# A change to a kernel

A Trainium2 kernel in raw Bass. Each change is traced through the code before it is run; then its result is given, and at the end why.

## The inputs

From the reference program:

~~~python
kernel_name = 'mk_macaron_d1_jaxref_r8_f1ea65'
~~~

The reference program's inputs, by name, type and shape:

~~~text
L0_attn_x: float32 [16, 512, 128]
L0_attn_w_q: float32 [128, 1024]
L0_attn_w_k: float32 [128, 1024]
L0_attn_w_v: float32 [128, 1024]
L0_attn_w_proj: float32 [1024, 128]
L0_attn_b_proj: float32 [128]
L0_attn_ln_gamma: float32 [128]
L0_attn_ln_beta: float32 [128]
L0_ffn_w_gate: float32 [352, 128]
L0_ffn_w_up: float32 [352, 128]
L0_ffn_w_down: float32 [128, 352]
~~~

## The kernel

This version passes the check below. Parts that the changes do not touch are left out, as marked.

~~~python
from contextlib import ExitStack
import concourse.bass as bass
from concourse import mybir
F32 = mybir.dt.float32
F32R = mybir.dt.float32r
ALU = mybir.AluOpType
ACT = mybir.ActivationFunctionType
AX = mybir.AxisListType
B, S, D = 16, 512, 128
NH, HD = 16, 64
PAIRS = NH // 2
NP = B * PAIRS
FF = 352
T = S // 128
# ... lines 15 to 26 left out
    def sb(self, name, shape, dt=F32):
        return self.ctx.enter_context(self.nc.sbuf_tensor(name, shape, dt))
    def ps(self, name, shape):
        return self.ctx.enter_context(self.nc.psum_tensor(name, shape, F32))
    def sem(self, name):
        return self.ctx.enter_context(self.nc.semaphore(name))
# ... lines 33 to 36 left out
def there(n, count):
    return not isinstance(n, int) or 0 <= n < count
def wait(eng, sem, count):
    if not isinstance(count, int) or count > 0:
        eng.wait_ge(sem, count)
class FirstLayer:
# ... lines 43 to 47 left out
    turn_h, down, add = (10, 12, 14, 15), 16, 17
    mom, scale, apply, turn_xm, xf, y0, beta = 18, 19, 20, 21, 22, 22, 32
class LastLayer:
    lead = -1
    mom, scale, apply, gamma = 14, 16, 17, 18
# ... lines 53 to 56 left out
    turn_h, down, add = (49, 50, 51, 52), 54, 55
def batch_at(layer, slot, b, t):
    c = b + layer.lead - slot // 32
    return [c] if slot % 32 == t and 0 <= c < B else []
# ... lines 61 to 64 left out
def half(n):
    return slice(64 * n, 64 * n + 64)
def tiles(ap):
    return ap.rearrange("p (t d) -> p t d", t=T)
def each_tile(ap):
    return ap[:, :].rearrange("p (o d) -> p o d", o=1).broadcast_to([128, T, D])
class Norm:
# ... lines 72 to 85 left out
    def moments(self, nc, dve, c, src):
        v = nc.vector
        for t in range(T):
            ins = v.bn_stats(self.stats[:, t, :], src[:, t * D:(t + 1) * D])
        ins.then_inc(self.s_stats, 1)
        dve.wait_ge(self.s_stats, c + 1)
        v.scalar_tensor_tensor(self.mean[:, :], self.stats[:, :, 1], -1.0, self.stats[:, :, 4], ALU.mult, ALU.subtract)
        for t in range(T):
            ins = v.bn_aggr(self.mv[:, t, :], self.stats[:, t, :])
        ins.then_inc(self.s_mom, 1)
        dve.wait_ge(self.s_mom, c + 1)
        v.tensor_scalar(self.mean[:, :], self.mean[:, :], 0.5, None, ALU.mult)
        v.tensor_scalar(self.var[:, :], self.mv[:, :, 1], self.eps, None, ALU.add).then_inc(self.s_var, 1)
    def scales(self, nc, pool, neg_half, c):
        g = nc.gpsimd
        pool.wait_ge(self.s_var, c + 1)
        g.tensor_tensor(self.rstd[:, :], self.var[:, :], neg_half[:, 0:T], ALU.pow).then_inc(self.s_rstd, 1)
        pool.wait_ge(self.s_rstd, c + 1)
        g.tensor_tensor(self.off[:, :], self.mean[:, :], self.rstd[:, :], ALU.mult).then_inc(self.s_off, 1)
    def apply(self, nc, act, c, dst, src):
        act.wait_ge(self.s_off, c + 1)
        for t in range(T):
            ins = nc.scalar.activation(dst[:, t * D:(t + 1) * D], src[:, t * D:(t + 1) * D], ACT.Identity,
                                       scale=self.rstd[:, t:t + 1], bias=self.off[:, t:t + 1])
        ins.then_inc(self.s_out, 1)
class Quant:
    def __init__(self, mem, name, n):
        self.amax, self.scale, self.tie, self.inv = (
            mem.sb(f"{name}_{k}", [128, n]) for k in ("amax", "scale", "tie", "inv"))
# ... lines 115 to 122 left out
    def maxima(self, nc, dve, c, val, b):
# ... lines 124 to 127 left out
        v.tensor_scalar(self.scale[:, b], self.amax[:, b], -SIXTH, -1e-12, ALU.mult, ALU.min).then_inc(self.s_scales, 1)
        dve.wait_ge(self.s_scales, c + 1)
        v.reciprocal(self.inv[:, b], self.tie[:, b]).then_inc(self.s_inv, 1)
    def divide(self, nc, pool, c, val, b):
        pool.wait_ge(self.s_inv, c + 1)
        nc.gpsimd.tensor_tensor(blocks(val), blocks(val), per_block(self.inv[:, b], b.stop - b.start),
                                ALU.mult).then_inc(self.s_scaled, 1)
    def magics(self, nc, act, c, magic, val):
        act.wait_ge(self.s_scaled, c + 1)
        nc.scalar.activation(magic, val, ACT.Abs, scale=STEPS).then_inc(self.s_magic, 1)
    def round(self, nc, dve, c, magic, val):
        dve.wait_ge(self.s_magic, c + 1)
        nc.vector.scalar_tensor_tensor(val, magic, LEAST, val, ALU.max, ALU.add).then_inc(self.s_added, 1)
        dve.wait_ge(self.s_added, c + 1)
        nc.vector.scalar_tensor_tensor(val, magic, LEAST, val, ALU.max, ALU.subtract).then_inc(self.s_grid, 1)
    def rescale(self, nc, pool, c, val, b):
        pool.wait_ge(self.s_grid, c + 1)
        nc.gpsimd.tensor_tensor(blocks(val), blocks(val), per_block(self.scale[:, b], b.stop - b.start),
                                ALU.mult).then_inc(self.s_quant, 1)
class Ffn:
# ... lines 148 to 154 stand in the diff
        self.hqT = mem.sb(f"{name}hqT", [128, FT, S])
        self.pF = mem.ps(f"{name}pF", [128, S])
        self.qx = Quant(mem, f"{name}qx", T * XB)
        self.qh = Quant(mem, f"{name}qh", T * HB)
        self.s_xqT_ps = mem.sem(f"{name}s_xqT_ps")
        self.s_xqT = mem.sem(f"{name}s_xqT")
# ... lines 161 to 178 left out
    def pe_turn(self, dst, src):
        return self.nc.tensor.transpose(dst, src, self.ident[:, :])
    def pe_x(self, pe, c):
        pe.wait_ge(self.qx.s_quant, c + 1)
        for t in range(T):
            ins = self.pe_turn(self.pF[:, t * D:(t + 1) * D], self.xn[:, t * D:(t + 1) * D])
        ins.then_inc(self.s_xqT_ps, 1)
    def pe_gate(self, pe, c, k):
# ... lines 187 to 190 left out
        for n in range(2):
            ins = self.nc.tensor.matmul(self.bank(c, k)[half(n), 0:FF], self.xqT[:, k * 128 + 64 * n:k * 128 + 64 * n + 64],
                                        self.wguT[:, 0, 0:FF], start=True, stop=True)
        ins.then_inc(self.s_gate, 1)
    def pe_up(self, pe, c, k):
# ... lines 196 to 201 left out
        for n in range(2):
            ins = self.nc.tensor.matmul(self.bank(c, k)[half(n), 0:FF], self.xqT[:, k * 128 + 64 * n:k * 128 + 64 * n + 64],
                                        self.wguT[:, 1, 0:FF], start=True, stop=True)
        ins.then_inc(self.s_up, 1)
    def pe_h(self, pe, c, k):
# ... lines 207 to 212 left out
        row = self.row(k)
        for ch in range(FT):
            f0 = min(ch * 128, FF - 128)
            ins = self.nc.tensor.transpose(self.pF[:, ch * 128:(ch + 1) * 128], row[:, f0:f0 + 128], self.ident[:, :])
        ins.then_inc(self.s_hT_ps, 1)
    def pe_down(self, pe, c):
        pe.wait_ge(self.s_hT, 4 * c + 4)
        for t in range(T):
            for ch in range(FT):
                for n in range(2):
                    ins = self.nc.tensor.matmul(self.pF[half(n), t * D:(t + 1) * D],
                                                self.hqT[:, ch, t * 128 + 64 * n:t * 128 + 64 * n + 64],
                                                self.wdT[:, ch, :], start=ch == 0, stop=ch == FT - 1)
        ins.then_inc(self.s_down, 1)
    def act_x(self, act, c):
        act.wait_ge(self.s_xqT_ps, c + 1)
        self.nc.scalar.activation(self.xqT[:, :], self.pF[:, :], ACT.Copy).then_inc(self.s_xqT, 1)
    def act_tanh(self, act, c, k):
        act.wait_ge(self.s_gate, 4 * c + k + 1)
        self.nc.scalar.activation(self.row(k), self.bank(c, k)[:, 0:FF], ACT.Tanh, scale=0.5).then_inc(self.s_tanh, 1)
    def act_h(self, act, c, k):
        act.wait_ge(self.s_hT_ps, 4 * c + k + 1)
        self.nc.scalar.activation(self.hqT[:, :, k * 128:(k + 1) * 128],
                                  self.pF[:, 0:FP].rearrange("p (c k) -> p c k", c=FT), ACT.Copy).then_inc(self.s_hT, 1)
# ... lines 237 to 240 left out
    def dve_silu(self, dve, c, k):
        dve.wait_ge(self.s_tanh, 4 * c + k + 1)
        self.nc.vector.scalar_tensor_tensor(self.row(k), self.row(k), 1.0, self.bank(c, k)[:, 0:FF],
                                            ALU.add, ALU.mult).then_inc(self.s_silu, 1)
    def dve_h(self, dve, c, k):
        dve.wait_ge(self.s_up, 4 * c + k + 1)
        self.nc.vector.scalar_tensor_tensor(self.row(k), self.row(k), 0.5, self.bank(c, k)[:, 0:FF],
                                            ALU.mult, ALU.mult).then_inc(self.s_h, 1)
# ... lines 249 to 265 left out
def make_program(nc, x_in, w_q, w_k, w_v, w_proj, b_proj, gamma_in, beta_in, w_gate, w_up, w_down, out):
    v, a, g, pe_ = nc.vector, nc.scalar, nc.gpsimd, nc.tensor
    x_g = x_in.rearrange("b (t p) d -> b p t d", p=128)
    out_g = out.rearrange("b (t p) d -> b p t d", p=128)
    KT = S // 128
    GP = 4
    ROUNDS = KT * (NP // GP)
    SCALE = float(HD) ** -0.5
    NW = FT * FP
    def steps(eng, body):
# ... lines 276 to 290 stand in the diff
        neg_half = m.sb("neg_half", [128, T])
        gamma = m.sb("gamma", [128, D])
        beta = m.sb("beta", [128, D])
# ... lines 294 to 300 stand in the diff
        sel = m.sb("sel", [128, 2, 128], F32R)
        xin = m.sb("xin", [128, T * D])
# ... lines 303 to 318 stand in the diff
        REC = m.sb("REC", [128, 4, 4])
        RC = m.sb("RC", [128, 2, 4, 4], F32R)
        RROW = m.sb("RROW", [128, S], F32R)
        nmax = [m.sb(f"nmax{i}", [128, 2, KT], F32R) for i in range(2)]
        pS = m.ps("pS", [128, 2, S])
        pX = m.ps("pX", [128, 2, S])
        pO = m.ps("pO", [128, S])
        pM = m.ps("pM", [128, S])
        F = Ffn(nc, m, "F", ident, wguT, wdT, 0)
        L = Ffn(nc, m, "L", ident, wguT, wdT, 1)
        F.spare, F.alone = (F.pF, pO, pM, pS[:, 0, :]), 0
        L.spare, L.alone = (L.pF, pO, pM, pS[:, 0, :]), B - 1
        norm_x = Norm(m, "nx", 1e-5)
        norm_x1 = Norm(m, "nx1", 1e-5)
        norm_y = Norm(m, "ny", 1e-6)
        norm_x2 = Norm(m, "nx2", 1e-5)
        s_ident = m.sem("s_ident")
        s_const = m.sem("s_const")
# ... lines 337 to 342 stand in the diff
        s_one = m.sem("s_one")
        s_zero = m.sem("s_zero")
        s_ones = m.sem("s_ones")
        s_x = m.sem("s_x")
        s_x1 = m.sem("s_x1")
# ... lines 348 to 360 stand in the diff
        s_va = m.sem("s_va")
        s_qlo = m.sem("s_qlo")
        s_klo = m.sem("s_klo")
        s_xs = m.sem("s_xs")
        s_max = m.sem("s_max")
        s_sh = m.sem("s_sh")
# ... lines 367 to 370 left out
        s_ot = m.sem("s_ot")
        s_l = m.sem("s_l")
        s_lrow = m.sem("s_lrow")
        s_lc = m.sem("s_lc")
        s_rec = m.sem("s_rec")
        s_rhi = m.sem("s_rhi")
        s_rlo = m.sem("s_rlo")
        s_rrow = m.sem("s_rrow")
        s_rb = m.sem("s_rb")
# ... lines 380 to 385 stand in the diff
                wraw = L.h[:, 0:NW].rearrange("p (k f) -> p k f", k=3)
                sp.dma_start(tiles(xin[:, :]), x_g[0]).then_inc(s_x, 16)
                sp.wait_ge(s_pad, 1)
                for k, w in enumerate((w_gate, w_up)):
                    sp.dma_start(wraw[:, k, 0:256].rearrange("p (t d) -> p t d", t=2),
                                 w[0:256, :].rearrange("(t p) d -> p t d", p=128)).then_inc(s_wraw, 16)
# ... lines 392 to 399 stand in the diff
                sp.wait_ge(s_ones, 5)
                def body(b, p, bpar):
                    i = PAIRS * b + p
                    new = 1 - p % 2
                    if p % 2 == 1 and there(i - 2, NP):
                        sp.wait_ge(s_rlo, i // 2)
                        for j in range(4):
                            for hl in range(2):
                                r = 4 * hl + j
                                sp.dma_start(RROW[r:r + 1, :].bitcast(F32), RC[:, hl, j, :].bitcast(F32)).then_inc(s_rrow, 16)
                    if there(i + 1, NP):
                        sp.wait_ge(s_max, 4 * (i + 2))
                        for hd in range(2):
                            sp.dma_start(SH[new][64 * hd:64 * hd + 1, :].bitcast(F32),
                                         nmax[new][:, hd, :].bitcast(F32)).then_inc(s_sh, 16)
                    if p == 4 and there(b + 2, B) and there(b + 1, B):
                        sp.wait_ge(s_x1, b + 2)
                        sp.dma_start(tiles(xin[:, :]), x_g[b + 2]).then_inc(s_x, 16)
                    if p == 6 and there(b - 2, B):
                        sp.wait_ge(s_res, b - 1)
                        sp.dma_start(out_g[b - 2], tiles(X2[b % 2][:, :])).then_inc(s_out, 16)
                    if p % 2 == 0 and there(i - 1, NP):
                        sp.wait_ge(s_lrow, i // 2)
                        for j in range(4):
                            sp.dma_start(LC[:, j, :], LROW[32 * j:32 * j + 1, :]).then_inc(s_lc, 16)
                steps(sp, body)
                sp.wait_ge(s_out, 16 * B)
            @block.gpsimd
            def _(pool):
                g.memset(L.h[:, 0:NW], 0.0).then_inc(s_pad, 1)
# ... lines 430 to 434 left out
                g.memset(ones[:, :], 1.0).then_inc(s_one, 1)
                pool.wait_ge(s_one, 1)
# ... lines 437 to 442 left out
                def first_ffn(b, t):
                    for c, k in parts_at(FirstLayer, FirstLayer.divide_h, b, t):
                        F.pool_divide_h(pool, c, k)
                    for c, k in parts_at(FirstLayer, FirstLayer.rescale_h, b, t):
                        F.pool_rescale_h(pool, c, k)
                    for c in batch_at(FirstLayer, FirstLayer.scale, b, t):
                        norm_x1.scales(nc, pool, neg_half, c)
# ... lines 450 to 456 stand in the diff
                                        ALU.add).then_inc(s_x1b, 1)
                    for c in batch_at(FirstLayer, FirstLayer.scale_x, b, t):
                        if c > 0:
                            norm_x.scales(nc, pool, neg_half, c)
                    for c in batch_at(FirstLayer, FirstLayer.divide_x, b, t):
                        if c > 0:
# ... lines 463 to 466 left out
                def last_ffn(b, t):
                    for c, k in parts_at(LastLayer, LastLayer.divide_h, b, t):
                        L.pool_divide_h(pool, c, k)
                    for c, k in parts_at(LastLayer, LastLayer.rescale_h, b, t):
                        L.pool_rescale_h(pool, c, k)
                    for c in batch_at(LastLayer, LastLayer.scale, b, t):
                        norm_y.scales(nc, pool, neg_half, c)
# ... lines 474 to 483 stand in the diff
                        L.pool_divide_x(pool, c)
                    for c in batch_at(LastLayer, LastLayer.rescale_x, b, t):
                        L.pool_rescale_x(pool, c)
                def body(b, p, bpar):
                    i = PAIRS * b + p
                    par = p % 2
                    for s in range(KT):
                        if s == 0 and p % 2 == 1 and there(i - 2, NP):
                            pool.wait_ge(s_rec, i // 2)
                            wait(pool, s_rrow, 128 * (i // 2 - 1))
                            g.tensor_tensor(RC[:, 0, :, :], REC[:, :, :],
                                            ones[:, 0:16].rearrange("p (h t) -> p h t", h=4), ALU.mult).then_inc(s_rhi, 1)
                            pool.wait_ge(s_rhi, i // 2)
                            g.tensor_tensor(RC[:, 1, :, :], REC[:, :, :], RC[:, 0, :, :].bitcast(F32),
                                            ALU.subtract).then_inc(s_rlo, 1)
                        first_ffn(b, 4 * p + s)
                        last_ffn(b, 4 * p + s)
                        if s == 1 and there(i, NP):
                            pool.wait_ge(s_exp, 4 * i + 2)
                            wait(pool, s_l, (i - 3) // 2 + 1)
                            for hd in range(2):
                                ins = g.tensor_tensor(ES[i % 3][:, hd, :], E[0][:, hd, :], E[1][:, hd, :], ALU.add)
                            ins.then_inc(s_add, 1)
                        if s > 1 and there(i, NP):
                            pool.wait_ge(s_exp, 4 * i + s + 1)
                            pool.wait_ge(s_add, 3 * i + s - 1)
                            for hd in range(2):
                                ins = g.tensor_tensor(ES[i % 3][:, hd, :], ES[i % 3][:, hd, :], E[s][:, hd, :], ALU.add)
                            ins.then_inc(s_add, 1)
                steps(pool, body)
            @block.scalar
            def _(act):
# ... lines 516 to 518 left out
                for k in range(3):
                    act.wait_ge(s_wT_ps, k + 1)
                    src = (pO, pM, pX[:, 0, :])[k]
                    dst = wguT[:, k, :] if k < 2 else wdT[:, :, :].rearrange("p t d -> p (t d)")
                    a.activation(dst, src[:, 0:FP], ACT.Copy, scale=1.0 if k < 2 else 0.5).then_inc(s_wT, 1)
                def first_ffn_psum(b, t):
                    for c in batch_at(FirstLayer, FirstLayer.turn_x + 1, b, t):
                        F.act_x(act, c)
                    for c, k in parts_behind(FirstLayer, FirstLayer.gate, b, t):
                        F.act_tanh(act, c, k)
                    for c, k in parts_behind(FirstLayer, FirstLayer.turn_h, b, t):
# ... lines 530 to 536 stand in the diff
                    for c, k in parts_behind(LastLayer, LastLayer.gate, b, t):
                        L.act_tanh(act, c, k)
                    for c, k in parts_behind(LastLayer, LastLayer.turn_h, b, t):
                        L.act_h(act, c, k)
# ... lines 541 to 549 stand in the diff
                    for c in batch_at(FirstLayer, FirstLayer.magic_x, b, t):
                        if c > 0:
                            F.act_magic_x(act, c)
                def last_ffn(b, t):
# ... lines 554 to 560 stand in the diff
                        L.act_magic_x(act, c)
                def body(b, p, bpar):
                    i = PAIRS * b + p
                    for s in range(KT):
                        t = 4 * p + s
                        first_ffn_psum(b, t)
                        last_ffn_psum(b, t)
                        if there(i, NP):
                            act.wait_ge(s_scores, 4 * i + s + 1)
                            wait(act, s_pv, 4 * i - 3 + s)
                            wait(act, s_add, 3 * i - 2 + max(s - 1, 0))
# ... lines 572 to 591 stand in the diff
                        last_ffn(b, t)
                steps(act, body)
            @block.vector
            def _(dve):
                for i in range(2):
                    v.memset(SH[i][:, :].bitcast(F32), 0.0)
                v.memset(RROW[:, :].bitcast(F32), 0.0)
                v.memset(onesr[:, :].bitcast(F32), 1.0).then_inc(s_ones, 1)
# ... lines 600 to 602 left out
                for j in range(2):
                    for hd in range(2):
                        r = 2 * j + hd
                        v.tensor_tensor(sel[0:8, j, half(hd)], ident[0:8, r:r + 1].broadcast_to([8, 64]),
                                        ident[0:8, 4 + r:5 + r].broadcast_to([8, 64]), ALU.add).then_inc(s_ones, 1)
# ... lines 608 to 615 left out
                def maxima(x, px, t):
                    if there(x, NP):
                        dve.wait_ge(s_xs, 4 * x + t + 1)
                        if t == 0:
                            wait(dve, s_sh, 32 * (x - 1))
                        v.tensor_reduce(nmax[px % 2][:, :, t:t + 1], pX[:, :, :], AX.X, ALU.max,
                                        negate=True).then_inc(s_max, 1)
                def first_ffn_psum(b, t):
# ... lines 624 to 627 left out
                    for c in batch_at(FirstLayer, FirstLayer.add, b, t):
                        dve.wait_ge(F.s_down, c + 1)
                        v.tensor_tensor(X1[c % 3][:, :], F.pF[:, :], xin[:, :], ALU.add).then_inc(s_x1, 1)
                def last_ffn_psum(b, t):
                    for c, k in parts_behind(LastLayer, LastLayer.gate, b, t):
                        L.dve_silu(dve, c, k)
                    for c, k in parts_behind(LastLayer, LastLayer.up, b, t):
                        L.dve_h(dve, c, k)
                    for c in batch_at(LastLayer, LastLayer.add, b, t):
# ... lines 637 to 642 stand in the diff
                        F.dve_round_h(dve, c, k)
                    for c in batch_at(FirstLayer, FirstLayer.mom, b, t):
                        dve.wait_ge(s_x1, c + 1)
                        norm_x1.moments(nc, dve, c, X1[c % 3])
                    for c in batch_at(FirstLayer, FirstLayer.mom_x, b, t):
# ... lines 648 to 657 left out
                def last_ffn(b, t):
                    for c, k in parts_at(LastLayer, LastLayer.max_h, b, t):
                        L.dve_max_h(dve, c, k)
                    for c, k in parts_at(LastLayer, LastLayer.round_h, b, t):
                        L.dve_round_h(dve, c, k)
                    for c in batch_at(LastLayer, LastLayer.mom, b, t):
                        dve.wait_ge(s_yacc, PAIRS // 2 * (c + 1))
                        norm_y.moments(nc, dve, c, Yacc[c % 2])
# ... lines 666 to 676 stand in the diff
                    for c in batch_at(LastLayer, LastLayer.max_x, b, t):
                        dve.wait_ge(norm_x2.s_out, c + 1)
                        L.dve_max_x(dve, c)
                    for c in batch_at(LastLayer, LastLayer.round_x, b, t):
                        L.dve_round_x(dve, c)
                def body(b, p, bpar):
                    i = PAIRS * b + p
                    par = p % 2
                    for s in range(KT):
                        t = 4 * p + s
                        if s == 0 and p % 2 == 1 and there(i - 2, NP):
                            dve.wait_ge(s_lc, 64 * (i // 2))
                            v.reciprocal(REC[:, :, :], LC[:, :, :]).then_inc(s_rec, 1)
# ... lines 690 to 709 stand in the diff
                            dve.wait_ge(s_proj, (i - 3) // 2)
                            dve.wait_ge(s_y0, bo + 1)
                            wait(dve, s_yacc, (i - 5) // 2)
                            v.tensor_tensor(Yacc[yp][:, :], pX[:, 0, :], Yacc[yp][:, :], ALU.add).then_inc(s_yacc, 1)
                        first_ffn(b, t)
# ... lines 715 to 717 left out
            def _(pe):
                pe.wait_ge(s_ident, 3)
                pe.wait_ge(L.qh.s_quant, 1)
                for k in range(3):
                    dst = (pO, pM, pX[:, 0, :])[k]
# ... lines 723 to 732 stand in the diff
                    if kt == 0:
                        pe.wait_ge(s_qlo, i + 1)
# ... lines 735 to 741 stand in the diff
                            ins = pe_.matmul(pS[:, hd, :], lhs, qq[half(hd), :], start=n == 0, stop=n == 3)
                    ins.then_inc(s_scores, 1)
                def for_maxima(x, px, t):
                    if there(x, NP):
                        if t == 0:
# ... lines 747 to 753 stand in the diff
                        ins.then_inc(s_xs, 1)
                def times_v(i, p, kt):
                    if there(i, NP):
                        of, j = (p // GP) % 2, p % GP
                        if j == 0:
# ... lines 759 to 764 stand in the diff
                            ins = pe_.matmul(pO[half(hd), :], VA[of][:, kt, j * 128 + 64 * hd:j * 128 + 64 * hd + 64],
                                             E[kt][:, hd, :], start=kt == 0, stop=kt == KT - 1)
                        ins.then_inc(s_pv, 1)
# ... lines 768 to 774 stand in the diff
                            ins = pe_.matmul(pM[r:r + 32, :], ones[:, 0:32], ES[(i - 2 + j) % 3][:, hd, :], start=True, stop=True)
                    ins.then_inc(s_l, 1)
                def project(i, p):
                    po = (p - 5) % PAIRS
                    pe.wait_ge(s_norm, i - 3)
                    pe.wait_ge(s_max, 4 * min(i + 2, NP))
                    wait(pe, s_yacc, (i - 5) // 2)
                    for t in range(T):
                        for j in range(2):
                            for n in range(2):
                                ins = pe_.matmul(pX[half(n), 0, t * 128:(t + 1) * 128],
                                                 ON[j][:, t * 128 + 64 * n:t * 128 + 64 * n + 64], wp[:, po + j, :],
                                                 start=j == 0, stop=j == 1)
# ... lines 788 to 794 stand in the diff
                            pe.wait_ge(s_wT, 3)
                        F.pe_gate(pe, c, k)
                    for c, k in parts_at(FirstLayer, FirstLayer.up, b, t):
                        F.pe_up(pe, c, k)
                    for c, k in parts_at(FirstLayer, FirstLayer.turn_h, b, t):
                        F.pe_h(pe, c, k)
                    for c in batch_at(FirstLayer, FirstLayer.down, b, t):
                        F.pe_down(pe, c)
                    for c in batch_at(FirstLayer, FirstLayer.turn_xm, b, t):
# ... lines 804 to 810 stand in the diff
                        wait(pe, s_res, c)
                        L.pe_x(pe, c)
                    for c, k in parts_at(LastLayer, LastLayer.gate, b, t):
                        L.pe_gate(pe, c, k)
                    for c, k in parts_at(LastLayer, LastLayer.up, b, t):
                        L.pe_up(pe, c, k)
                    for c, k in parts_at(LastLayer, LastLayer.turn_h, b, t):
                        L.pe_h(pe, c, k)
                    for c in batch_at(LastLayer, LastLayer.down, b, t):
# ... lines 820 to 876 stand in the diff
        "L0_attn_ln_gamma", "L0_attn_ln_beta", "L0_ffn_w_gate", "L0_ffn_w_up", "L0_ffn_w_down"]
def kernel(**inputs):
    import numpy as _np
    import concourse.bacc as _bacc
    from concourse import mybir as _mybir
# ... lines 882 to 892 left out
~~~

## The check

Each version is built for the chip and then run in the instruction-level simulator with its race detector on. The run must end, and the outputs must be finite and agree with the reference within bounds. A version can fail by a data race, a semaphore race, a deadlock, NaN or inf, wrong values, a read of memory that it has not written, or a refusal by the build. The simulator fills memory that was never written with NaN and refuses most reads of bytes that still belong to an earlier tile. The race detector takes semaphore waits and drains, with what follows from them, as order. Queue order serves between TensorE's matmuls and transposes, except in the row-tile case below; on another engine it does not order a compute instruction's write after an earlier compute instruction's read, whatever the distance. It also counts as data races, when nothing orders them, two engines on one PSUM bank and 32-partition quadrant, reads included; two matmuls from different row tiles of one tiling mode into one bank and quadrant; and two Pool instructions in which different Q7 cores both read or both write the same 16 partitions, the cores being counted from each operand's start partition. A wait on an engine's compute instruction covers its earlier compute instructions. Most reads of SBUF or PSUM bytes last written under another tensor's name are refused, padding included.

## Change 1, to the kernel above

~~~diff
--- before.py
+++ after.py
@@ -148,7 +148,6 @@
     def __init__(self, nc, mem, name, ident, wguT, wdT, w0):
         self.nc, self.ident, self.wguT, self.wdT, self.w0 = nc, ident, wguT, wdT, w0
         self.xn = mem.sb(f"{name}xn", [128, T * D])
-        self.xm = mem.sb(f"{name}xm", [128, T * D])
         self.xqT = mem.sb(f"{name}xqT", [128, S])
         self.h = mem.sb(f"{name}h", [128, T * FF])
         self.mag = mem.sb(f"{name}mag", [128, T * FF])
@@ -276,15 +275,14 @@
         for b in range(-2, B + 2):
             for p in range(PAIRS):
                 body(b, p, b % 2)
+    def v_place(r):
+        c, k = r // 8, r % 8
+        p, s = ((-2, 0), (-1, 0), (0, 0), (0, 3), (1, 0), (2, 0), (3, 0), (4, 0))[k]
+        return PAIRS * c + p, 3 if c == 0 and k < 2 else s
     def rounds_at(i, s):
-        if s == 2:
-            return {-1: (0,), 0: (2,)}.get(i, ())
-        if s == 3:
-            return (1,) if i == -1 else (i + 3,) if 0 <= i < ROUNDS - 3 else ()
-        return ()
-    def round_place(i, p, bpar, r):
-        k = r if r < 4 else p + 3
-        return k % 4, (k // 4) % 2, (bpar if k < 8 else 1 - bpar) if k >= 3 else 0
+        return [r for r in range(max(i - 8, 0), min(i + 9, ROUNDS)) if v_place(r) == (i, s)]
+    def rounds_until(i, s):
+        return sum(v_place(r) <= (i, s) for r in range(ROUNDS))
     with ExitStack() as scope:
         m = Mem(nc, scope)
         ident = m.sb("ident", [128, 128])
@@ -294,7 +292,8 @@
         bproj = m.sb("bproj", [128, D])
         wguT = m.sb("wguT", [128, 2, FP])
         wdT = m.sb("wdT", [128, FT, D])
-        w_raw = m.sb("w_raw", [128, 3, NH * HD])
+        wv = m.sb("wv", [128, NH * HD])
+        W = [m.sb(f"W{k}", [128, 2, NH * HD], F32R) for k in ("hi", "lo")]
         wp = m.sb("wp", [128, PAIRS, D])
         ones = m.sb("ones", [128, 128])
         onesr = m.sb("onesr", [128, 128], F32R)
@@ -303,16 +302,17 @@
         X1 = [m.sb(f"X1{i}", [128, T * D]) for i in range(3)]
         Yacc = [m.sb(f"Yacc{i}", [128, T * D]) for i in range(2)]
         X2 = [m.sb(f"X2{i}", [128, T * D]) for i in range(2)]
-        xf = [m.sb(f"xf{i}", [128, S]) for i in range(2)]
-        QH = [m.sb(f"QH{i}", [128, S], F32R) for i in range(4)]
-        QL = [m.sb(f"QL{i}", [128, S], F32R) for i in range(4)]
-        KH = [m.sb(f"KH{i}", [128, S], F32R) for i in range(4)]
-        KL = [m.sb(f"KL{i}", [128, S], F32R) for i in range(4)]
+        xf = m.sb("xf", [128, S])
+        xs = [m.sb(f"xs{k}", [128, S], F32R) for k in ("hi", "lo")]
+        QH = [m.sb(f"QH{i}", [128, S], F32R) for i in range(3)]
+        QL = [m.sb(f"QL{i}", [128, S], F32R) for i in range(3)]
+        KH = [m.sb(f"KH{i}", [128, S], F32R) for i in range(3)]
+        KL = [m.sb(f"KL{i}", [128, S], F32R) for i in range(3)]
         SH = [m.sb(f"SH{i}", [128, S], F32R) for i in range(2)]
         VA = [m.sb(f"VA{i}", [128, KT, S]) for i in range(2)]
         E = [m.sb(f"E{kt}", [128, 2, S]) for kt in range(KT)]
         ES = [m.sb(f"ES{i}", [128, 2, S]) for i in range(3)]
-        OT = [m.sb(f"OT{i}", [128, S]) for i in range(4)]
+        OT = [m.sb(f"OT{i}", [128, S]) for i in range(3)]
         ON = [m.sb(f"ON{i}", [128, S]) for i in range(2)]
         LROW = m.sb("LROW", [128, S])
         LC = m.sb("LC", [128, 4, 4])
@@ -337,6 +337,8 @@
         s_wraw = m.sem("s_wraw")
         s_raw = m.sem("s_raw")
         s_pad = m.sem("s_pad")
+        s_whi = m.sem("s_whi")
+        s_wlo = m.sem("s_wlo")
         s_wT_ps = m.sem("s_wT_ps")
         s_wT = m.sem("s_wT")
         s_wp = m.sem("s_wp")
@@ -348,13 +350,13 @@
         s_x1b = m.sem("s_x1b")
         s_xmT_ps = m.sem("s_xmT_ps")
         s_xf = m.sem("s_xf")
+        s_xlo = m.sem("s_xlo")
         s_y0 = m.sem("s_y0")
         s_gam = m.sem("s_gam")
         s_x2 = m.sem("s_x2")
         s_res = m.sem("s_res")
         s_out = m.sem("s_out")
-        s_q = m.sem("s_q")
-        s_k = m.sem("s_k")
+        s_qk = m.sem("s_qk")
         s_v = m.sem("s_v")
         s_qhi = m.sem("s_qhi")
         s_khi = m.sem("s_khi")
@@ -380,6 +382,7 @@
         s_norm = m.sem("s_norm")
         s_proj = m.sem("s_proj")
         s_yacc = m.sem("s_yacc")
+        raw = [E[k][:, :, :].rearrange("p h n -> p (h n)") for k in range(2)]
         with nc.Block() as block:
             @block.sync
             def _(sp):
@@ -392,8 +395,8 @@
                     sp.dma_start(wraw[0:FF - 256, k, 256:384], w[256:FF, :]).then_inc(s_wraw, 16)
                 sp.dma_start(wraw[:, 2, 0:256], w_down[:, 0:256]).then_inc(s_wraw, 16)
                 sp.dma_start(wraw[:, 2, 256 + FP - FF:FP], w_down[:, 256:FF]).then_inc(s_wraw, 16)
-                for k, w in enumerate((w_q, w_k, w_v)):
-                    sp.dma_start(w_raw[:, k, :], w).then_inc(s_raw, 16)
+                for dst, w in ((raw[0], w_q), (raw[1], w_k), (wv[:, :], w_v)):
+                    sp.dma_start(dst, w).then_inc(s_raw, 16)
                 sp.dma_start(wp[:, :, :], w_proj.rearrange("(j p) d -> p j d", p=128)).then_inc(s_wp, 16)
                 for dst, src in ((gamma, gamma_in), (beta, beta_in), (bproj, b_proj)):
                     sp.dma_start(dst[:, :], src.rearrange("(a d) -> a d", a=1).broadcast_to([128, D])).then_inc(s_const, 16)
@@ -450,7 +453,7 @@
                     for c in batch_at(FirstLayer, FirstLayer.y0, b, t):
                         pool.wait_ge(norm_x1.s_out, c + 1)
                         wait(pool, norm_y.s_out, c - 1)
-                        g.tensor_tensor(tiles(Yacc[c % 2][:, :]), tiles(F.xm[:, :]), each_tile(bproj),
+                        g.tensor_tensor(tiles(Yacc[c % 2][:, :]), tiles(F.xn[:, :]), each_tile(bproj),
                                         ALU.add).then_inc(s_y0, 1)
                     for c in batch_at(FirstLayer, FirstLayer.beta, b, t):
                         g.tensor_tensor(tiles(X1[c % 3][:, :]), tiles(X1[c % 3][:, :]), each_tile(beta),
@@ -474,10 +477,10 @@
                     for c in batch_at(LastLayer, LastLayer.gamma, b, t):
                         if c < B - 1:
                             pool.wait_ge(norm_y.s_out, c + 1)
-                            g.tensor_tensor(tiles(L.xm[:, :]), tiles(L.xm[:, :]), each_tile(gamma), ALU.mult).then_inc(s_gam, 1)
+                            g.tensor_tensor(tiles(L.xn[:, :]), tiles(L.xn[:, :]), each_tile(gamma), ALU.mult).then_inc(s_gam, 1)
                             pool.wait_ge(s_gam, c + 1)
                             wait(pool, s_out, 16 * (c - 1))
-                            g.tensor_tensor(X2[c % 2][:, :], L.xm[:, :], X1[c % 3][:, :], ALU.add).then_inc(s_x2, 1)
+                            g.tensor_tensor(X2[c % 2][:, :], L.xn[:, :], X1[c % 3][:, :], ALU.add).then_inc(s_x2, 1)
                     for c in batch_at(LastLayer, LastLayer.scale_x, b, t):
                         norm_x2.scales(nc, pool, neg_half, c)
                     for c in batch_at(LastLayer, LastLayer.divide_x, b, t):
@@ -530,7 +533,8 @@
                         F.act_h(act, c, k)
                     for c in batch_at(FirstLayer, FirstLayer.xf, b, t):
                         act.wait_ge(s_xmT_ps, c + 1)
-                        a.activation(xf[c % 2][:, :], F.pF[:, :], ACT.Copy).then_inc(s_xf, 1)
+                        a.activation(xs[0][:, :], F.pF[:, :], ACT.Copy)
+                        a.activation(xf[:, :], F.pF[:, :], ACT.Copy).then_inc(s_xf, 1)
                 def last_ffn_psum(b, t):
                     for c in batch_at(LastLayer, LastLayer.turn_x + 1, b, t):
                         L.act_x(act, c)
@@ -541,9 +545,14 @@
                 def first_ffn(b, t):
                     for c, k in parts_at(FirstLayer, FirstLayer.magic_h, b, t):
                         F.act_magic_h(act, c, k)
+                    for c in batch_at(FirstLayer, FirstLayer.down, b, t):
+                        if c == 0:
+                            act.wait_ge(s_raw, 48)
+                            for k in range(2):
+                                a.activation(W[0][:, k, :], raw[k], ACT.Copy).then_inc(s_whi, 1)
                     for c in batch_at(FirstLayer, FirstLayer.apply, b, t):
                         wait(act, s_y0, c)
-                        norm_x1.apply(nc, act, c, F.xm, X1[c % 3])
+                        norm_x1.apply(nc, act, c, F.xn, X1[c % 3])
                     for c in batch_at(FirstLayer, FirstLayer.apply_x, b, t):
                         if c > 0:
                             norm_x.apply(nc, act, c, F.xn, xin)
@@ -554,7 +563,7 @@
                     for c, k in parts_at(LastLayer, LastLayer.magic_h, b, t):
                         L.act_magic_h(act, c, k)
                     for c in batch_at(LastLayer, LastLayer.apply, b, t):
-                        norm_y.apply(nc, act, c, L.xm, Yacc[c % 2])
+                        norm_y.apply(nc, act, c, L.xn, Yacc[c % 2])
                     for c in batch_at(LastLayer, LastLayer.apply_x, b, t):
                         norm_x2.apply(nc, act, c, L.xn, X2[c % 2])
                     for c in batch_at(LastLayer, LastLayer.magic_x, b, t):
@@ -572,20 +581,18 @@
                             a.activation(E[s][:, :, :], pS[:, :, :], ACT.Exp).then_inc(s_exp, 1)
                         if s == 0 and there(i - 1, NP):
                             act.wait_ge(s_pv, 4 * i)
-                            wait(act, s_norm, i - 4)
-                            a.activation(OT[(p - 1) % 4][:, :], pO[:, :], ACT.Copy).then_inc(s_ot, 1)
-                        if s == 0 and there(i + 2, NP):
-                            act.wait_ge(s_q, i + 3)
-                            a.activation(QH[(p + 2) % 4][:, :], pM[:, :], ACT.Copy, scale=SCALE).then_inc(s_qhi, 1)
+                            wait(act, s_norm, i - 3)
+                            a.activation(OT[(i - 1) % 3][:, :], pO[:, :], ACT.Copy).then_inc(s_ot, 1)
                         if s == 1 and there(i + 2, NP):
-                            act.wait_ge(s_k, i + 3)
-                            a.activation(KH[(p + 2) % 4][:, :], pM[:, :], ACT.Copy).then_inc(s_khi, 1)
+                            act.wait_ge(s_qk, i + 3)
+                            a.activation(QH[(i + 2) % 3][:, :], pM[:, :], ACT.Copy, scale=SCALE).then_inc(s_qhi, 1)
+                            a.activation(KH[(i + 2) % 3][:, :], pO[:, :], ACT.Copy).then_inc(s_khi, 1)
                         if s == 2 and p % 2 == 0 and there(i - 1, NP):
                             act.wait_ge(s_l, i // 2)
                             wait(act, s_lc, 64 * (i // 2 - 1))
                             a.activation(LROW[:, :], pM[:, :], ACT.Copy).then_inc(s_lrow, 1)
                         for r in rounds_at(i, s):
-                            kt, of, _ = round_place(i, p, bpar, r)
+                            kt, of = r % 4, (r // 4) % 2
                             act.wait_ge(s_v, r + 1)
                             a.activation(VA[of][:, kt, :], pM[:, :], ACT.Copy).then_inc(s_va, 1)
                         first_ffn(b, t)
@@ -637,6 +644,14 @@
                         dve.wait_ge(L.s_down, c + 1)
                         v.tensor_tensor(X2[c % 2][:, :], L.pF[:, :], X2[c % 2][:, :], ALU.add).then_inc(s_res, 1)
                 def first_ffn(b, t):
+                    for c in batch_at(FirstLayer, FirstLayer.xf, b, t):
+                        dve.wait_ge(s_xf, c + 1)
+                        v.tensor_tensor(xs[1][:, :], F.pF[:, :], xs[0][:, :].bitcast(F32), ALU.subtract).then_inc(s_xlo, 1)
+                    for c in batch_at(FirstLayer, FirstLayer.down, b, t):
+                        if c == 0:
+                            for k in range(2):
+                                dve.wait_ge(s_whi, k + 1)
+                                v.tensor_tensor(W[1][:, k, :], raw[k], W[0][:, k, :].bitcast(F32), ALU.subtract).then_inc(s_wlo, 1)
                     for c, k in parts_at(FirstLayer, FirstLayer.max_h, b, t):
                         F.dve_max_h(dve, c, k)
                     for c, k in parts_at(FirstLayer, FirstLayer.round_h, b, t):
@@ -666,11 +681,11 @@
                     for c in batch_at(LastLayer, LastLayer.gamma, b, t):
                         if c == B - 1:
                             dve.wait_ge(norm_y.s_out, c + 1)
-                            v.tensor_tensor(tiles(L.xm[:, :]), tiles(L.xm[:, :]), each_tile(gamma), ALU.mult).then_inc(s_gam, 1)
+                            v.tensor_tensor(tiles(L.xn[:, :]), tiles(L.xn[:, :]), each_tile(gamma), ALU.mult).then_inc(s_gam, 1)
                             dve.wait_ge(s_gam, c + 1)
                             dve.wait_ge(s_x1b, c + 1)
                             wait(dve, s_out, 16 * (c - 1))
-                            v.tensor_tensor(X2[c % 2][:, :], L.xm[:, :], X1[c % 3][:, :], ALU.add).then_inc(s_x2, 1)
+                            v.tensor_tensor(X2[c % 2][:, :], L.xn[:, :], X1[c % 3][:, :], ALU.add).then_inc(s_x2, 1)
                     for c in batch_at(LastLayer, LastLayer.mom_x, b, t):
                         dve.wait_ge(s_x2, c + 1)
                         norm_x2.moments(nc, dve, c, X2[c % 2])
@@ -690,20 +705,19 @@
                         if s == 3 and there(i - 3, NP):
                             dve.wait_ge(s_rb, i - 2)
                             wait(dve, s_proj, (i - 3) // 2)
-                            v.tensor_tensor(ON[(p - 3) % 2][:, :], OT[(p - 3) % 4][:, :], pM[:, :], ALU.mult).then_inc(s_norm, 1)
+                            v.tensor_tensor(ON[(p - 3) % 2][:, :], OT[(i - 3) % 3][:, :], pM[:, :], ALU.mult).then_inc(s_norm, 1)
                         first_ffn_psum(b, t)
                         last_ffn_psum(b, t)
                         if s < 2:
                             maxima(i + 1, p + 1, s + 2)
                         else:
                             maxima(i + 2, p, s - 2)
-                        if s == 0 and there(i + 2, NP):
+                        if s == 1 and there(i + 2, NP):
                             dve.wait_ge(s_qhi, i + 3)
-                            v.scalar_tensor_tensor(QL[(p + 2) % 4][:, :], pM[:, :], SCALE, QH[(p + 2) % 4][:, :].bitcast(F32),
+                            v.scalar_tensor_tensor(QL[(i + 2) % 3][:, :], pM[:, :], SCALE, QH[(i + 2) % 3][:, :].bitcast(F32),
                                                    ALU.mult, ALU.subtract).then_inc(s_qlo, 1)
-                        if s == 1 and there(i + 2, NP):
                             dve.wait_ge(s_khi, i + 3)
-                            v.scalar_tensor_tensor(KL[(p + 2) % 4][:, :], pM[:, :], 1.0, KH[(p + 2) % 4][:, :].bitcast(F32),
+                            v.scalar_tensor_tensor(KL[(i + 2) % 3][:, :], pO[:, :], 1.0, KH[(i + 2) % 3][:, :].bitcast(F32),
                                                    ALU.mult, ALU.subtract).then_inc(s_klo, 1)
                         if s == 1 and p % 2 == 1 and there(i - 4, NP):
                             bo, yp = (b, bpar) if p >= 4 else (b - 1, 1 - bpar)
@@ -723,10 +737,14 @@
                     for ch in range(FT):
                         ins = F.pe_turn(dst[:, ch * 128:(ch + 1) * 128], L.h[:, k * FP + ch * 128:k * FP + (ch + 1) * 128])
                     ins.then_inc(s_wT_ps, 1)
-                def per_head(k, p, x):
-                    for hd in range(2):
-                        ins = pe_.matmul(pM[half(hd), :], w_raw[:, k, p * 128 + 64 * hd:p * 128 + 64 * hd + 64], x,
-                                         start=True, stop=True)
+                def query_key(p):
+                    cols = slice(p * 128, p * 128 + 128)
+                    for turn in range(2):
+                        for n, (w, x) in enumerate(((0, 0), (0, 1), (1, 0))):
+                            for side in range(2):
+                                k = (side + turn) % 2
+                                ins = pe_.matmul((pM, pO)[k][:, :], W[w][half(side), k, cols], xs[x][half(side), :],
+                                                 start=turn == 0 and n == 0, stop=turn == 1 and n == 2)
                     return ins
                 def scores(i, p, kt):
                     cols = slice(kt * 128, kt * 128 + 128)
@@ -735,7 +753,7 @@
                         pe.wait_ge(s_klo, i + 1)
                         pe.wait_ge(s_sh, 32 * (i + 1))
                     wait(pe, s_exp, 4 * i + kt)
-                    f = p % 4
+                    f = i % 3
                     for n, (kk, qq) in enumerate(((KH[f], QH[f]), (KH[f], QL[f]), (KL[f], QH[f]), (onesr, SH[p % 2]))):
                         for hd in range(2):
                             lhs = kk[half(hd), :] if n == 3 else kk[half(hd), cols]
@@ -747,7 +765,7 @@
                             pe.wait_ge(s_khi, x + 1)
                             wait(pe, s_yacc, (x - 5) // 2)
                         wait(pe, s_max, 4 * x + t)
-                        f = px % 4
+                        f = x % 3
                         for hd in range(2):
                             ins = pe_.matmul(pX[:, hd, :], QH[f][half(hd), :].rearrange("p (q t) -> p t q", t=KT)[:, t, :], KH[f][half(hd), :],
                                              start=True, stop=True)
@@ -759,6 +777,7 @@
                             pe.wait_ge(s_va, i + kt + 1)
                         if kt == 0:
                             wait(pe, s_ot, i)
+                            pe.wait_ge(s_klo, min(i + 3, NP))
                         if not there(i + 1, NP):
                             pe.wait_ge(s_exp, 4 * i + kt + 1)
                         for hd in range(2):
@@ -768,7 +787,7 @@
                 def row_sums(i):
                     pe.wait_ge(s_add, 3 * i)
                     wait(pe, s_norm, min(i - 3, NP))
-                    pe.wait_ge(s_klo, min(i + 3, NP))
+                    pe.wait_ge(s_qlo, min(i + 3, NP))
                     for j in range(2):
                         for hd in range(2):
                             r = 32 * (2 * j + hd)
@@ -788,7 +807,7 @@
                     ins.then_inc(s_proj, 1)
                 def first_ffn(b, t):
                     for c in batch_at(FirstLayer, FirstLayer.turn_x, b, t):
-                        wait(pe, s_xf, c)
+                        wait(pe, s_xlo, c)
                         F.pe_x(pe, c)
                     for c, k in parts_at(FirstLayer, FirstLayer.gate, b, t):
                         if c == 0 and k == 0:
@@ -804,7 +823,7 @@
                         pe.wait_ge(norm_x1.s_out, c + 1)
                         pe.wait_ge(s_x1, c + 1)
                         for n in range(T):
-                            ins = F.pe_turn(F.pF[:, n * D:(n + 1) * D], F.xm[:, n * D:(n + 1) * D])
+                            ins = F.pe_turn(F.pF[:, n * D:(n + 1) * D], F.xn[:, n * D:(n + 1) * D])
                         ins.then_inc(s_xmT_ps, 1)
                 def last_ffn(b, t):
                     for c in batch_at(LastLayer, LastLayer.turn_x, b, t):
@@ -820,57 +839,55 @@
                         L.pe_down(pe, c)
                 def body(b, p, bpar):
                     i = PAIRS * b + p
-                    x = xf[bpar if p + 2 < PAIRS else 1 - bpar][:, :]
-                    p2 = (p + 2) % PAIRS
                     for s in range(KT):
                         if there(i, NP):
                             scores(i, p, s)
                         if s == 3 and there(i - 3, NP):
                             pe.wait_ge(s_rrow, 128 * ((i - 1) // 2))
                             pe.wait_ge(s_lrow, min(i, NP) // 2)
-                            pe.wait_ge(s_klo, min(i + 3, NP))
+                            pe.wait_ge(s_qlo, min(i + 3, NP))
                             wait(pe, s_norm, i - 3)
                             pe_.matmul(pM[:, :], sel[0:64, (i - 3) % 2, :], RROW[0:64, :], start=True, stop=True).then_inc(s_rb, 1)
                         if s < 2:
                             for_maxima(i + 1, p + 1, s + 2)
                         else:
                             for_maxima(i + 2, p + 2, s - 2)
-                        if s == 0:
-                            times_v(i - 1, (p - 1) % PAIRS, KT - 1)
-                        else:
-                            times_v(i, p, s - 1)
-                        if s == 0 and there(i + 2, NP):
+                        if s == 1 and there(i + 2, NP):
                             if p == 6:
-                                pe.wait_ge(s_xf, b + 2)
+                                pe.wait_ge(s_xlo, b + 2)
                             if i == -2:
-                                pe.wait_ge(s_raw, 48)
+                                pe.wait_ge(s_wlo, 2)
                                 pe.wait_ge(s_wp, 16)
                                 pe.wait_ge(s_ones, 5)
                                 pe.wait_ge(s_one, 1)
-                            wait(pe, s_va, min(i + 3, ROUNDS) if i > 0 else 2 if i == 0 else 0)
-                            per_head(0, p2, x).then_inc(s_q, 1)
-                        if s == 1 and there(i + 2, NP):
-                            pe.wait_ge(s_qlo, i + 3)
-                            per_head(1, p2, x).then_inc(s_k, 1)
+                            wait(pe, s_va, rounds_until(i, 0))
+                            wait(pe, s_ot, i)
+                            query_key((p + 2) % PAIRS).then_inc(s_qk, 1)
+                        if s == 0:
+                            times_v(i - 1, (p - 1) % PAIRS, KT - 1)
+                        if s == 2:
+                            times_v(i, p, 0)
+                            times_v(i, p, 1)
+                        if s == 3:
+                            times_v(i, p, 2)
+                        if s == 1 and p % 2 == 1 and there(i - 4, NP):
+                            project(i, p)
                         first_ffn(b, 4 * p + s)
                         last_ffn(b, 4 * p + s)
-                        if s == 1 and p % 2 == 1 and there(i - 4, NP):
-                            project(i, p)
                         if s == 2 and p % 2 == 0 and there(i - 1, NP):
                             row_sums(i)
                         for r in rounds_at(i, s):
-                            kt, of, xb = round_place(i, p, bpar, r)
-                            pe.wait_ge(s_klo, min(i + 3, NP))
+                            kt, of = r % 4, (r // 4) % 2
                             wait(pe, s_va, r)
-                            if there(i - 3, NP):
-                                pe.wait_ge(s_norm, i - 2)
-                            elif i == 2:
+                            pe.wait_ge(s_qlo, i + 3 if s == 3 else i + 2)
+                            wait(pe, s_norm, i - 2 if s == 3 else i - 3)
+                            if i == 3:
                                 pe.wait_ge(s_lrow, 1)
-                            if p == 5:
+                            if p == 6:
                                 pe.wait_ge(s_xf, b + 2)
                             for n in range(2):
-                                ins = pe_.matmul(pM[half(n), :], xf[xb][:, kt * 128 + 64 * n:kt * 128 + 64 * n + 64],
-                                                 w_raw[:, 2, of * S:of * S + S], start=True, stop=True)
+                                ins = pe_.matmul(pM[half(n), :], xf[:, kt * 128 + 64 * n:kt * 128 + 64 * n + 64],
+                                                 wv[:, of * S:of * S + S], start=True, stop=True)
                             ins.then_inc(s_v, 1)
                 steps(pe, body)
 _INS = ["L0_attn_x", "L0_attn_w_q", "L0_attn_w_k", "L0_attn_w_v", "L0_attn_w_proj", "L0_attn_b_proj",
~~~

### Trace

1. The diff in order.
- `F.xm`/`L.xm` are dropped; norm output, y0, gamma and the transposes use `xn`.
- `round_place` becomes `v_place`/`rounds_at`/`rounds_until`.
- `w_raw` becomes `wv` plus `W` (hi, lo, F32R). `xf` becomes one buffer, and `xs` (hi, lo) is new.
- QH/QL/KH/KL/OT go from 4 buffers to 3, indexed by `i % 3`.
- `s_whi`, `s_wlo`, `s_xlo` and `s_qk` are new; `s_q` and `s_k` go. `raw` views E[0] and E[1].
- SP loads w_q and w_k into `raw`. ACT writes W[0], `xs[0]` and `xf`; DVE writes `xs[1]` and W[1].
- Q lands in pM and K in pO, both at s == 1. `query_key` replaces `per_head`; `times_v` waits s_klo; `project` moves later.

2. Space: xm gives back 4 KiB, w_raw 12, one xf 2, four Q/K buffers 8, one OT 2: 28 KiB per partition. Added are wv 4, W 16, xs 4: 24 KiB. The total falls by 4 KiB, so space closes.

3. Do W and raw have writers before their readers? SP fills raw[0], raw[1] and wv with three DMAs on s_raw, and ACT does `act.wait_ge(s_raw, 48)`, the full count. ACT writes W[0][k] and increments s_whi; DVE waits `k + 1`, reads raw and W[0], and increments s_wlo. PE at i == -2 does `pe.wait_ge(s_wlo, 2)`. The raw bytes are E[0] and E[1], used under the same tensor name. The first Exp into E needs scores(0), which needs s_qlo, which needs the query after s_wlo 2. The read of raw is therefore over before Exp overwrites it.

4. xs and xf: ACT writes xs[0] then xf, with s_xf on the second; a wait on it covers the first. DVE waits `s_xf, c + 1`, subtracts xs[0] from pF and increments s_xlo. PE at p == 6 waits `s_xlo, b + 2`. For batch 0, b = -1 and the count is 1: right. The last query for a batch is at p = 5, s = 1 (t = 21); the overwrite is at slot 22, after the transposes that signal s_xmT_ps, which come later on PE. That wait covers the older PE reads of xs. The last V round of a batch is k = 7 at p = 4, s = 0, earlier still. pF is next written by pe_x, which waits `s_xlo, c`.

5. Three Q/K buffers: at step i, s = 1, ACT writes QH[(i+2) % 3], the slot of head i-1. Scores(i-1) finished issuing at step i-1, s = 3, and ACT waits `s_qk, i + 3`, a later PE instruction, so those reads are covered. QL and KL follow on DVE after s_qhi and s_khi, also after s_qk. OT: head i-1 goes to slot (i-1) % 3, last held by head i-4; `wait(act, s_norm, i - 3)` means heads 0 to i-4 were normalised. Closed.

6. pM hand-over before the query at s = 1. With a V round at s = 0, `rounds_until(i, 0)` includes it and s_va covers the ACT read. At p = 5 there is no round at s = 0; the last pM user is the rb matmul at step i-1, s = 3, read by DVE for ON. The query has no s_norm wait. Is that open? At s = 0 PE ran for_maxima(i+1, .., 2) behind `s_max >= 4*(i+1) + 2`. That increment comes from DVE's maxima(i+1, .., 1) at step i-1, s = 3, issued after the ON multiply. The wait covers the earlier ON read. Closed by the s_max wait.

7. V rounds and row sums: the round at (0, 0) of c = 1 is i = 8, waiting s_qlo 10 (query at step 7) and s_norm 6 (rb at step 7, head 4 plus earlier ones: heads 0 to 4 need 5, and i - 3 = 5 is what s = 0 asks). The right count is 5, so the figure 6 above was the s = 3 one. At i = 3, row_sums(2) precedes without an rb, and `pe.wait_ge(s_lrow, 1)` covers it. Row sums wait `s_qlo, i + 3`, the query of this very step.

8. pO: the query's K half writes pO at s = 1 after `wait(pe, s_ot, i)`, which covers ACT's read of head i-1. times_v(i, 0) moves to s = 2 and waits `s_klo, i + 3`, after both ACT and DVE have read K. Closed against other engines.

9. Now the matmuls within `query_key`, by hand. `k = (side + turn) % 2`; stationary `W[w][half(side), k, cols]`, moving `xs[x][half(side), :]`, so each contracts over 64 partitions starting at 0 (side 0) or 64 (side 1). Each writes all 128 partitions of pM (k = 0) or pO (k = 1).
- turn 0, n = 0..2: side 0 → pM from rows 0; side 1 → pO from rows 64.
- turn 1, n = 0..2: side 0 → k = 1, pO from rows 0; side 1 → k = 0, pM from rows 64.

The operand's start partition selects the row tile, as the Trainium skill's TensorE page says. So both 64-row tiles write pO, and both write pM, in all four quadrants.

10. Question: does anything order the two tiles within a bank? The sixth matmul (turn 0, n = 2, side 1) writes pO from rows 64; the seventh (turn 1, n = 0, side 0) writes pO from rows 0, with no wait or increment in between. The only increment is `.then_inc(s_qk, 1)` on the twelfth. For pM the fifth (rows 0) and the eighth (rows 64) are likewise separated only by queue order. The check takes queue order between TensorE instructions except across row tiles. The Trainium skill's PSUM page says different row tiles may not access one bank at the same time, that software must synchronise them, and that two row tiles on one bank and quadrant were measured to raise a collision.

11. Could the alternation save it? Within a turn the two tiles go to different banks, so neighbouring pairs are safe; only the turn boundary swaps banks, and there nothing waits. Compare `scores`: hd 0 uses rows 0 into pS[:, 0], hd 1 rows 64 into pS[:, 1], one tile per bank throughout; for_maxima does the same with pX. The removed `per_head` contracted 128 partitions. So the pattern is new. Both tiles have the same size, 64 rows by 128 columns, hence one tiling mode. This stays open.

12. Remaining: F.xn now carries both the quantised x and the norm_x1 output. y0 on Pool and the transposes on PE read it before norm_x.apply refills it; the slots of apply_x and scale_x are left out, so that place cannot be settled here. L.xn: apply_x waits norm_x2's s_off, which follows s_x2 and thus the gamma reads. Numerically the three products hi·hi, hi·lo, lo·hi summed over both halves give the full product; start falls on the first write to each bank and stop on the last.

13. Weighing: hand-overs between engines close where printed. The row-tile swap at the turn boundary of `query_key` is on every schedule, first met at i = -2, on pO and then pM. A data race is the forecast.

Verdict before the run: it fails with a data race (chance of passing: 8 in 100).

### Result

The version failed with a data race.

~~~text
PsumBankConflict: PSUM bank conflict (core 0): PE WRITE(pO) and the earlier PE WRITE(pO) both use PSUM bank 4, partitions 0-31, and nothing orders them: the earlier instruction is PE instruction #75 and engine PE is only synchronized with PE instructions through #69. PSUM collision: two Tensor Engine matmuls from different row tiles (stationary operands at SBUF partitions 64 and 0, tiling mode 64x128) write the same PSUM bank quadrant (partitions 0-127 and 0-127) without ordering. The PE array runs different row tiles of one tiling mode concurrently; on trn2 this is NRT error 1004 (PSUM_COLLISION) at 4 or more fp32 columns per matmul and silently wrong sums at 1-2 columns.
Prior Instruction I-13590 :  PE Matmult out=[dt.float32@pO_set:[[512, 128], [1, 512]]] in=[dt.float32r@xshi_set+32768:[[512, 64], [1, 512]], dt.float32r@Wlo_set+132096:[[2048, 64], [1, 128]]] start_tensor_calc=False stop_tensor_calc=False tile_size=(64, 128) tile_position=(64, 0) 
Current Instruction I-13591 :  PE Matmult out=[dt.float32@pO_set:[[512, 128], [1, 512]]] in=[dt.float32r@xshi_set:[[512, 64], [1, 512]], dt.float32r@Whi_set+1024:[[2048, 64], [1, 128]]] start_tensor_calc=False stop_tensor_calc=False tile_size=(64, 128) tile_position=(0, 0) 
~~~

## Trying a fix

Steps 9 to 11 found it: PE WRITE(pO) I-13590, tile_position (64, 0), is turn 0's last matmul, Wlo with xshi; I-13591, (0, 0), opens turn 1. The 64x128 tiles swap banks there without a wait. This repair supplies PE completion at that boundary, which covers pM too.

~~~diff
--- before.py
+++ after.py
@@ -585,5 +585,5 @@
                             a.activation(OT[(i - 1) % 3][:, :], pO[:, :], ACT.Copy).then_inc(s_ot, 1)
                         if s == 1 and there(i + 2, NP):
-                            act.wait_ge(s_qk, i + 3)
+                            act.wait_ge(s_qk, 2 * i + 6)
                             a.activation(QH[(i + 2) % 3][:, :], pM[:, :], ACT.Copy, scale=SCALE).then_inc(s_qhi, 1)
                             a.activation(KH[(i + 2) % 3][:, :], pO[:, :], ACT.Copy).then_inc(s_khi, 1)
@@ -738,7 +738,10 @@
                         ins = F.pe_turn(dst[:, ch * 128:(ch + 1) * 128], L.h[:, k * FP + ch * 128:k * FP + (ch + 1) * 128])
                     ins.then_inc(s_wT_ps, 1)
-                def query_key(p):
+                def query_key(i, p):
                     cols = slice(p * 128, p * 128 + 128)
                     for turn in range(2):
+                        if turn == 1:
+                            ins.then_inc(s_qk, 1)
+                            pe.wait_ge(s_qk, 2 * i + 5)
                         for n, (w, x) in enumerate(((0, 0), (0, 1), (1, 0))):
                             for side in range(2):
@@ -863,5 +866,5 @@
                             wait(pe, s_va, rounds_until(i, 0))
                             wait(pe, s_ot, i)
-                            query_key((p + 2) % PAIRS).then_inc(s_qk, 1)
+                            query_key(i, (p + 2) % PAIRS).then_inc(s_qk, 1)
                         if s == 0:
                             times_v(i - 1, (p - 1) % PAIRS, KT - 1)
~~~

The sixth matmul's increment covers all of turn 0 before either bank changes row tile. At i = -2 PE waits for 1 and ACT for 2; each step adds 2, so both counts stay exact. The next query follows waits that descend from ACT's. No memory or semaphore is added, and PE waits only on work already issued, so no cycle arises. The main remaining risk is a hidden fault in the shared F.xn, whose apply_x slot is not printed. Chance of passing: 80 in 100.

The patched version passed the check.

The pass confirms that turn 0 had to complete before turn 1, on pO at least; no run tested pM alone, and the patched version was not run on a chip. The patch cures the fault: the wait for `2 * i + 5` makes PE wait for all six matmuls of turn 0, and ACT's wait for `2 * i + 6` keeps the readers right. It gives up the overlap of the two turns.

## Why change 1 failed

The deciding rule is in the message and on the Trainium skill's PSUM page: different row tiles may not access one bank at the same time, and software must order them. Queue order does not.

A chip would be expected to raise the collision error: that page measured error 1004 at four or more columns, and these matmuls write 512. This kernel was not run on one.

The old `per_head` was safe because it contracted all 128 partitions.

The trace in hindsight. Steps 9 and 10 decided it, and step 13 places the first occurrence at i = -2.

Step 1 is false in "`project` moves later": the call stood after `last_ffn` and now stands before `first_ffn`, so it moves earlier. Step 7 first says "s_norm 6"; at s = 0, i = 8 the value is 5, as the same step then states. Step 12 overstates in "the full product": hi·hi, hi·lo and lo·hi leave out the lo·lo term, so the sum only approximates it.

The result settles step 11's doubt: alternating banks did not save the turn boundary. The pM pair, fifth and eighth, is likely the same fault but is not named by the message. Step 12's F.xn reuse rested on left-out slots; the patched version keeps it and passes in the simulator.

To carry over. When matmuls from different row tiles of one tiling mode write one PSUM bank and quadrant, whether they accumulate or not, list the row tile of each matmul per bank. Wherever the tile changes, look for a semaphore wait or a drain, direct or through other waits, that makes the earlier matmul complete first, since TensorE queue order does not order different row tiles.
